# A change to a kernel

A Trainium2 kernel in Tile. Each change is traced through the code before it is run; then its result is given, and at the end why.

## The inputs

From the reference program:

~~~python
kernel_name = 'mk_adj_preln_d4_adj_256_7b1ac9'
~~~

The reference program's inputs, by name, type and shape:

~~~text
x: float32 [128, 128, 256]
adj: float32 [128, 128]
L0_gnn_edge_bias: float32 [128, 256]
L0_gnn_gate_weight: float32 [256, 1]
L0_gnn_bias_gate: float32 [128, 1]
L0_gnn_out_edge_bias: float32 [128, 256]
L0_gnn_out_gate_weight: float32 [256, 1]
L0_gnn_out_bias_gate: float32 [128, 1]
L0_gnn_loop_gate: float32 [256, 1]
L1_gnn_Wqkv: float32 [256, 768]
L1_gnn_Wo: float32 [256, 256]
L2_gnn_W1: float32 [256, 512]
L2_gnn_W2: float32 [512, 1024]
L2_gnn_W3: float32 [1024, 256]
L3_gnn_W1: float32 [512, 256]
L3_gnn_b1: float32 [512]
L3_gnn_g1: float32 [512]
L3_gnn_be1: float32 [512]
L3_gnn_W2: float32 [256, 512]
L3_gnn_b2: float32 [256]
L3_gnn_g2: float32 [256]
L3_gnn_be2: float32 [256]
~~~

## The kernel

This version passes the check below.

~~~python
from contextlib import ExitStack
import concourse.bass as bass
import concourse.tile as tile
from concourse import mybir
from concourse.masks import make_identity
from concourse._compat import with_exitstack
FP = mybir.dt.float32
AF = mybir.ActivationFunctionType
ALU = mybir.AluOpType
AX = mybir.AxisListType
PSUM = bass.MemoryType.PSUM
DRAM = bass.MemoryType.DRAM
P = 128
LN_EPS = 1e-5
BN_EPS = 1e-5
NEG = -1e30
@with_exitstack
def kernel_body(
    ctx: ExitStack,
    tc: tile.TileContext,
    x: bass.AP,
    adj: bass.AP,
    edge_bias: bass.AP,
    gate_weight: bass.AP,
    bias_gate: bass.AP,
    out_edge_bias: bass.AP,
    out_gate_weight: bass.AP,
    out_bias_gate: bass.AP,
    loop_gate: bass.AP,
    Wqkv: bass.AP,
    Wo: bass.AP,
    W1: bass.AP,
    W2: bass.AP,
    W3: bass.AP,
    bW1: bass.AP,
    b1: bass.AP,
    g1: bass.AP,
    be1: bass.AP,
    bW2: bass.AP,
    b2: bass.AP,
    g2: bass.AP,
    be2: bass.AP,
    out: bass.AP,
):
    nc = tc.nc
    B, N, D = x.shape
    G = 4
    NG = B // G
    T = G * N
    DC = D // P
    H1 = W1.shape[1]
    HC1 = H1 // P
    H2 = W2.shape[1]
    HC2 = H2 // P
    F1 = bW1.shape[0]
    FC = F1 // P
    assert N == P and T == 512 and D == 256 and H1 == 512 and B % G == 0
    const = ctx.enter_context(tc.tile_pool(name="const", bufs=1))
    scratch = ctx.enter_context(tc.tile_pool(name="scratch", bufs=1, space=DRAM))
    psum = ctx.enter_context(tc.tile_pool(name="psum", bufs=8, space=PSUM))
    def bank(shape, name):
        return psum.tile(shape, FP, tag="bank", name=name)
    def rows(w):
        return w.rearrange("(c p) f -> p c f", p=P)
    ident = const.tile([P, P], FP, name="ident")
    make_identity(nc, ident)
    adj_sb = const.tile([P, P], FP, name="adj_sb")
    nc.sync.dma_start(adj_sb, adj)
    zs = ExitStack()
    zp = zs.enter_context(tc.tile_pool(name="zp", bufs=2, side="right"))
    ZT = {}
    passA = ExitStack()
    weights = passA.enter_context(tc.tile_pool(name="weights", bufs=1))
    xin = passA.enter_context(tc.tile_pool(name="xin", bufs=4))
    X = {}
    def load_x(g):
        X[g] = xin.tile([P, G, D], FP, tag="x", name=f"x_{g}")
        nc.sync.dma_start(X[g], x[g * G : (g + 1) * G].rearrange("b n d -> n b d"))
    load_x(0)
    w1 = weights.tile([P, DC, H1], FP, name="w1")
    w2 = weights.tile([P, HC1, H2], FP, name="w2")
    w3 = weights.tile([P, HC2, D], FP, name="w3")
    eb = weights.tile([P, D], FP, name="eb")
    oeb = weights.tile([P, D], FP, name="oeb")
    gw = weights.tile([P, 3, D], FP, name="gw")
    gb = const.tile([P, 3], FP, name="gb")
    nhalf = const.tile([P, 8], FP, name="nhalf")
    adjT = const.tile([P, P], FP, name="adjT")
    ain = const.tile([P, P], FP, name="ain")
    aout = const.tile([P, P], FP, name="aout")
    maskb = const.tile([P, P], FP, name="maskb")
    a2T = const.tile([P, P], FP, name="a2T")
    ahT = const.tile([P, P], FP, name="ahT")
    m_qk = weights.tile([P, DC, D], FP, name="m_qk")
    w_vo = weights.tile([P, DC, D], FP, name="w_vo")
    bw1T = weights.tile([P, DC, F1], FP, name="bw1T")
    NV = 3 * FC + 3 * DC
    vecs = const.tile([P, NV], FP, name="vecs")
    stats1 = const.tile([P, FC, NG, 6], FP, name="stats1")
    stats2 = const.tile([P, DC, NG, 6], FP, name="stats2")
    nc.gpsimd.memset(nhalf, -0.5)
    nc.gpsimd.memset(gb, 0.0)
    for i, v in enumerate((gate_weight, out_gate_weight, loop_gate)):
        nc.scalar.dma_start(
            gw[:, i, :], bass.AP(tensor=v.tensor, offset=v.offset, ap=[[0, P], [1, D]])
        )
    nc.scalar.dma_start(gb[:, 0:1], bias_gate)
    nc.scalar.dma_start(gb[:, 1:2], out_bias_gate)
    w = passA.enter_context(tc.tile_pool(name="work", bufs=2))
    small = passA.enter_context(tc.tile_pool(name="small", bufs=4))
    wide1 = w.tile([P, HC2 * T], FP, tag="h2T", name="wide1", bufs=1)
    wide2 = w.tile([P, 3 * HC2 * T // 4], FP, tag="h2s", name="wide2", bufs=1)
    taken = {}
    def part_of(tile_, *shape):
        n = 1
        for k in shape:
            n *= k
        at = taken.get(id(tile_), 0)
        taken[id(tile_)] = at + n
        flat = tile_[:, at : at + n]
        return flat.rearrange("p (a b) -> p a b", a=shape[0]) if len(shape) == 2 else flat
    wqkv, wT = part_of(wide2, DC, 3 * D), part_of(wide2, 3 * DC, D)
    wo = part_of(wide1, DC, D)
    bw1, bw2, bw2t = part_of(wide1, FC, D), part_of(wide1, DC, F1), part_of(wide1, FC, D)
    an, anT, dscr, f = (part_of(wide1, P) for _ in range(4))
    pos = dscr
    vrow = small.tile([NV, P], FP, name="vrow", bufs=1)
    deg = small.tile([P, 4], FP, name="deg", bufs=1)
    dinv = small.tile([P, 1], FP, name="dinv", bufs=1)
    nc.sync.dma_start(wqkv, rows(Wqkv))
    nc.sync.dma_start(wo, rows(Wo))
    nc.sync.dma_start(eb, edge_bias)
    nc.sync.dma_start(oeb, out_edge_bias)
    load_x(1)
    nc.sync.dma_start(w1, rows(W1))
    nc.sync.dma_start(w2, rows(W2))
    load_x(2)
    nc.sync.dma_start(w3, rows(W3))
    nc.sync.dma_start(bw1, rows(bW1))
    nc.sync.dma_start(bw2, rows(bW2))
    at = 0
    for v in (b1, g1, be1, b2, g2, be2):
        k = v.shape[0] // P
        nc.sync.dma_start(vrow[at : at + k, :], v.rearrange("(c p) -> c p", p=P))
        at += k
    def inv_sqrt(dst, src, eps):
        if eps:
            nc.vector.tensor_scalar(dst, src, eps, None, ALU.add)
            src = dst
        nc.gpsimd.tensor_tensor(dst, src, nhalf[:, : dst.shape[1]], ALU.pow)
    BW2T = scratch.tile([P, FC, D], FP, name="BW2T")
    def turned(dst, src, nr, name):
        ncol = src.shape[-1] // P
        for c in range(ncol):
            pt = bank([P, nr, P], f"{name}_{c}")
            for r in range(nr):
                nc.tensor.transpose(pt[:, r, :], src[:, r, c * P : (c + 1) * P], ident)
            nc.scalar.copy(dst[:, c, :].rearrange("p (r q) -> p r q", r=nr), pt)
    pa = bank([P, P], "pa")
    nc.tensor.transpose(pa, adj_sb, ident)
    nc.vector.tensor_copy(adjT, pa)
    for dst, src in ((ain, adj_sb), (aout, adjT)):
        nc.vector.tensor_scalar(pos, src, 0.0, None, ALU.is_gt)
        nc.vector.scalar_tensor_tensor(f, src, 0.0, pos, ALU.min, ALU.add)
        nc.vector.tensor_tensor(dst, f, adj_sb, ALU.mult)
    SETS = {}
    def prepare():
        turned(wT, wqkv, DC, "wqkvT")
        for dst, l0, right, name in (
            (m_qk, 0, wT[:, DC : 2 * DC, :], "pqk"),
            (w_vo, 2 * DC, wo, "pvo"),
        ):
            for i in range(DC):
                pw = bank([P, D], f"{name}_{i}")
                for j in range(DC):
                    nc.tensor.matmul(
                        pw, wT[:, l0 + j, i * P : (i + 1) * P], right[:, j, :],
                        start=(j == 0), stop=(j == DC - 1),
                    )
                nc.scalar.copy(dst[:, i, :], pw)
        yield
        nc.gpsimd.affine_select(
            out=maskb, in_=adj_sb, compare_op=ALU.is_ge, fill=NEG, base=0,
            pattern=[[-1, P]], channel_multiplier=1,
        )
        SETS["q"], SETS["v"] = seven_of(m_qk, "m_qk"), seven_of(w_vo, "w_vo")
        yield
        nc.vector.tensor_tensor(a2T, adjT, adjT, ALU.mult)
        SETS["1"] = seven_of(w1, "w1")
        yield
        SETS["2"] = seven_of(w2, "w2")
        SETS["3"] = seven_of(w3, "w3")
        yield
        turned(bw1T, bw1, FC, "bw1T")
        turned(bw2t, bw2, DC, "bw2T")
        nc.sync.dma_start(BW2T, bw2t)
        yield
        nc.vector.tensor_tensor(an, adj_sb, ident, ALU.add)
        nc.vector.tensor_tensor(anT, adjT, ident, ALU.add)
        nc.vector.tensor_reduce(deg[:, 0:1], anT, AX.X, ALU.add)
        nc.vector.tensor_reduce(deg[:, 1:2], an, AX.X, ALU.add)
        nc.vector.scalar_tensor_tensor(
            dscr, an, 1.0, ident, ALU.mult, ALU.mult, accum_out=deg[:, 2:3]
        )
        nc.vector.tensor_tensor(deg[:, 3:4], deg[:, 0:1], deg[:, 1:2], ALU.add)
        nc.vector.tensor_tensor(deg[:, 3:4], deg[:, 3:4], deg[:, 2:3], ALU.subtract)
        inv_sqrt(dinv, deg[:, 3:4], 0.0)
        nc.vector.tensor_scalar(an, an, dinv, None, ALU.mult)
        ph = bank([P, P], "ph")
        nc.tensor.transpose(ph, an, ident)
        nc.vector.tensor_scalar(ahT, ph, dinv, None, ALU.mult)
        pv = bank([P, NV], "pv")
        nc.tensor.transpose(pv, vrow, ident[:NV, :NV])
        nc.vector.tensor_copy(vecs, pv)
        yield
        SETS["b"] = seven_of(bw1T, "bw1T")
    o1 = 3 * FC
    b1_c, g1_c, be1_c = (vecs[:, i * FC : (i + 1) * FC] for i in range(3))
    b2_c, g2_c, be2_c = (vecs[:, o1 + i * DC : o1 + (i + 1) * DC] for i in range(3))
    LAST = NG - 1
    Z = [scratch.tile([P, FC, T], FP, name=f"z_{g}") for g in range(NG)]
    X3 = [scratch.tile([P, G, D], FP, name=f"x3_{g}") for g in range(NG)]
    def norm(g, layer):
        xt = X[g]
        st = small.tile([P, G, 6], FP, tag="st", name=f"st{layer}_{g}")
        mv = small.tile([P, G, 2], FP, tag="mv", name=f"mv{layer}_{g}")
        for b in range(G):
            nc.vector.bn_stats(st[:, b, :], xt[:, b, :])
        for b in range(G):
            nc.vector.bn_aggr(mv[:, b, :], st[:, b, :])
        rs = small.tile([P, G], FP, tag="rs", name=f"rs{layer}_{g}")
        inv_sqrt(rs, mv[:, :, 1], LN_EPS)
        sh = small.tile([P, G], FP, tag="sh", name=f"sh{layer}_{g}")
        nc.vector.scalar_tensor_tensor(sh, mv[:, :, 0], -1.0, rs, ALU.mult, ALU.mult)
        h = w.tile([P, G, D], FP, tag="h", name=f"h{layer}_{g}", bufs=3)
        for b in range(G):
            nc.scalar.activation(
                h[:, b, :], xt[:, b, :], AF.Relu, bias=sh[:, b : b + 1], scale=rs[:, b : b + 1]
            )
        return h
    def mixed(dst, src, aT, name):
        for c in range(src.shape[-1] // P):
            pm = bank([P, G, P], f"{name}_{c}")
            for b in range(G):
                nc.tensor.matmul(
                    pm[:, b, :], src[:, b, c * P : (c + 1) * P], aT, start=True, stop=True
                )
            nc.vector.tensor_copy(dst[:, c, :], pm.rearrange("p b n -> p (b n)"))
    def quarters(a):
        k, t = a.shape[1] // 2, a.shape[2] // 2
        return a[:, :k, :t], a[:, k:, :t], a[:, :k, t:], a[:, k:, t:]
    def seven_of(b, name):
        b11, b21, b12, b22 = quarters(b)
        extra = weights.tile([P, 3, b.shape[1] // 2, b.shape[2] // 2], FP, name=f"{name}_s")
        t1, t2, t4n = (extra[:, i] for i in range(3))
        nc.gpsimd.tensor_tensor(t1, b12, b11, ALU.subtract)
        nc.gpsimd.tensor_tensor(t2, b22, t1, ALU.subtract)
        nc.gpsimd.tensor_tensor(t4n, b21, t2, ALU.subtract)
        nc.gpsimd.tensor_tensor(b12, b22, b12, ALU.subtract)
        return b11, b21, b22, t4n, t1, t2, b12
    def sums(engine, a, extra, s3=None):
        a11, a12, a21, a22 = a
        s3 = a21 if s3 is None else s3
        s1, s2, s4 = (extra[:, i] for i in range(3))
        engine.tensor_tensor(s1, a21, a22, ALU.add)
        engine.tensor_tensor(s2, s1, a11, ALU.subtract)
        engine.tensor_tensor(s4, a12, s2, ALU.subtract)
        engine.tensor_tensor(s3, a11, a21, ALU.subtract)
        return a11, a12, s4, a22, s1, s2, s3
    def quarters_t(aT):
        return quarters(aT)
    def rows_by_half(a_r, b_r, wide):
        def product(r, pb, first):
            nk = a_r[r].shape[1]
            for rr in range(2):
                for c in range(nk):
                    nc.tensor.matmul(
                        pb[:, rr, :], a_r[r][:, c, rr * P : (rr + 1) * P], b_r[r][:, c, :wide],
                        start=(first and rr == 0 and c == 0), stop=(c == nk - 1),
                        skip_group_check=True,
                    )
        return product
    def columns_by_half(a_r, b_r, j0):
        def product(r, pb, first):
            nk = a_r[r].shape[1]
            for jj in range(2):
                at = (j0 + jj) * P
                for c in range(nk):
                    nc.tensor.matmul(
                        pb[:, jj, :], b_r[r][:, c, at : at + P], a_r[r][:, c, :],
                        start=(first and jj == 0 and c == 0), stop=(c == nk - 1),
                        skip_group_check=True,
                    )
        return product
    def seven(product, put, shape, name):
        def kept(pb, i):
            t = w.tile(shape, FP, tag="kept", name=f"{name}_t{i}", bufs=6)
            nc.scalar.copy(t, pb)
            return t
        px = bank(shape, f"{name}_x")
        product(0, px, True)
        t1 = kept(px, 1)
        yield
        py = bank(shape, f"{name}_y")
        product(1, py, True)
        put((0, 0), py, t1)
        yield
        pz = bank(shape, f"{name}_z")
        product(4, pz, True)
        t5 = kept(pz, 5)
        yield
        product(5, px, False)
        t2 = kept(px, 2)
        yield
        product(2, pz, False)
        put((0, 1), pz, t2)
        yield
        product(6, px, False)
        put((1, 1), px, t5)
        yield
        product(3, px, False)
        put((1, 0), px, None)
        yield
    def layer0(g):
        xt = X[g]
        h = norm(g, 0)
        yield
        gl = small.tile([P, G, 3], FP, tag="gl", name=f"gl_{g}")
        gs = w.tile([P, D], FP, tag="gs", name=f"gs_{g}", bufs=1)
        for b in range(G):
            for i in range(3):
                nc.vector.scalar_tensor_tensor(
                    gs, h[:, b, :], 1.0, gw[:, i, :], ALU.mult, ALU.mult,
                    accum_out=gl[:, b, i : i + 1],
                )
            if b == 1:
                yield
        nc.vector.tensor_tensor(gl, gl, gb[:, None, :].to_broadcast([P, G, 3]), ALU.add)
        gt = small.tile([P, G, 3], FP, tag="gt", name=f"gt_{g}")
        nc.scalar.activation(gt, gl, AF.Sigmoid)
        yield
        um = w.tile([P, 2, G, D], FP, tag="um", name=f"m_{g}", bufs=1)
        bias = um[:, 0]
        cmb, cmbT = (
            um[:, 1, 2 * k : 2 * k + 2, :].rearrange("p a (b n) -> p (a b) n", n=P) for k in range(2)
        )
        for b in range(G):
            nc.scalar.activation(bias[:, b, :], eb, AF.Copy, scale=gt[:, b, 0:1])
            nc.scalar.activation(cmb[:, b, :], ain, AF.Copy, scale=gt[:, b, 0:1])
            nc.vector.scalar_tensor_tensor(
                cmb[:, b, :], aout, gt[:, b, 1:2], cmb[:, b, :], ALU.mult, ALU.add
            )
            nc.vector.scalar_tensor_tensor(
                cmb[:, b, :], ident, gt[:, b, 2:3], cmb[:, b, :], ALU.mult, ALU.add
            )
        yield
        for b in range(G):
            nc.vector.scalar_tensor_tensor(
                bias[:, b, :], oeb, gt[:, b, 1:2], bias[:, b, :], ALU.mult, ALU.add
            )
        pc = bank([P, G, P], f"pc_{g}")
        for b in range(G):
            nc.tensor.transpose(pc[:, b, :], cmb[:, b, :], ident)
        nc.vector.tensor_copy(cmbT, pc)
        yield
        for q in range(G // 2):
            pm = bank([P, 2, D], f"pm_{g}_{q}")
            for r in range(2):
                b = 2 * q + r
                nc.tensor.matmul(pm[:, r, :], cmbT[:, b, :], h[:, b, :], start=True, stop=True)
            half = slice(2 * q, 2 * q + 2)
            nc.vector.tensor_tensor(bias[:, half, :], pm, bias[:, half, :], ALU.add)
        yield
        nc.vector.scalar_tensor_tensor(xt, bias, 0.0, xt, ALU.max, ALU.add)
        yield
    def layer1(g):
        xt = X[g]
        h = norm(g, 1)
        yield
        hT = w.tile([P, DC, T], FP, tag="dT", name=f"hT_{g}", bufs=2)
        for c in range(DC):
            pt = bank([P, G, P], f"pt_{g}_{c}")
            for b in range(G):
                nc.tensor.transpose(pt[:, b, :], h[:, b, c * P : (c + 1) * P], ident)
            nc.scalar.copy(hT[:, c, :], pt.rearrange("p b n -> p (b n)"))
        ex = w.tile([P, 4, 1, T // 2], FP, tag="ex", name=f"hs_{g}", bufs=2)
        hs = sums(nc.vector, quarters_t(hT), ex, ex[:, 3])
        yield
        qv = w.tile([P, 2, DC, 2, D], FP, tag="qv", name=f"qv_{g}", bufs=1)
        def product(r, pb, first):
            nc.tensor.matmul(
                pb[:, 0, :], SETS["q"][r][:, 0, :], hs[r][:, 0, :],
                start=first, stop=True, skip_group_check=True,
            )
            for rr in range(2):
                nc.tensor.matmul(
                    pb[:, 1, rr * P : (rr + 1) * P], hs[r][:, 0, rr * P : (rr + 1) * P],
                    SETS["v"][r][:, 0, :], start=False, stop=True, skip_group_check=True,
                )
        def put(ij, pb, other):
            dst = qv[:, ij[0], ij[1]]
            if other is None:
                nc.scalar.copy(dst, pb)
            else:
                nc.vector.tensor_tensor(dst, pb, other, ALU.add)
        yield from seven(product, put, [P, 2, D], f"pqv_{g}")
        def v_of(b):
            return qv[:, b // 2, :, 1, (b % 2) * P : (b % 2 + 1) * P]
        ps = bank([P, G, P], f"ps_{g}")
        for b in range(G):
            for c in range(DC):
                nc.tensor.matmul(
                    ps[:, b, :], qv[:, b // 2, c, 0, (b % 2) * P : (b % 2 + 1) * P],
                    hT[:, c, b * P : (b + 1) * P],
                    start=(c == 0), stop=(c == DC - 1),
                )
        p = w.tile([P, G, P], FP, tag="p", name=f"p_{g}", bufs=1)
        nc.vector.scalar_tensor_tensor(
            p, ps, 1.0 / D**0.5, maskb[:, None, :].to_broadcast([P, G, P]), ALU.mult, ALU.add
        )
        nmax = small.tile([P, G], FP, tag="nmax", name=f"nmax_{g}")
        nc.vector.tensor_reduce(nmax, p, AX.X, ALU.max, negate=True)
        psumr = small.tile([P, G], FP, tag="psumr", name=f"psumr_{g}")
        for b in range(G):
            nc.scalar.activation(
                p[:, b, :], p[:, b, :], AF.Exp, bias=nmax[:, b : b + 1],
                accum_out=psumr[:, b : b + 1],
            )
        rsum = small.tile([P, G], FP, tag="rsum", name=f"rsum_{g}")
        nc.vector.reciprocal(rsum, psumr)
        yield
        pp = bank([P, G, P], f"pp_{g}")
        for b in range(G):
            nc.tensor.transpose(pp[:, b, :], p[:, b, :], ident)
        pT = w.tile([P, G, P], FP, tag="pT", name=f"pT_{g}", bufs=1)
        nc.vector.tensor_copy(pT, pp)
        yield
        for q in range(G // 2):
            py = bank([P, 2, D], f"py_{g}_{q}")
            for r in range(2):
                b = 2 * q + r
                nc.tensor.matmul(py[:, r, :], pT[:, b, :], v_of(b), start=True, stop=True)
            for r in range(2):
                b = 2 * q + r
                nc.vector.scalar_tensor_tensor(
                    xt[:, b, :], py[:, r, :], rsum[:, b : b + 1], xt[:, b, :], ALU.mult, ALU.add
                )
        yield
        h = norm(g, 2)
        yield
        mT = w.tile([P, DC, T], FP, tag="dT", name=f"mT_{g}", bufs=2)
        mixed(mT, h, a2T, f"pm2_{g}")
        ex = w.tile([P, 3, 1, T // 2], FP, tag="ex", name=f"ms_{g}", bufs=2)
        ms = sums(nc.vector, quarters_t(mT), ex)
        yield
        u = w.tile([P, G, H1], FP, tag="um", name=f"u_{g}", bufs=1)
        def put(ij, pb, other):
            i, j = ij
            dst = u[:, 2 * i : 2 * i + 2, j * H1 // 2 : (j + 1) * H1 // 2]
            if other is None:
                nc.scalar.activation(dst, pb, AF.Relu)
            else:
                nc.vector.tensor_tensor(dst, pb, other, ALU.add)
                nc.scalar.activation(dst, dst, AF.Relu)
        yield from seven(
            rows_by_half(ms, SETS["1"], H1 // 2), put, [P, 2, H1 // 2], f"pu_{g}"
        )
        uT = w.tile([P, HC1, T], FP, tag="uT", name=f"uT_{g}", bufs=1)
        mixed(uT, u, a2T, f"pmu_{g}")
        ex = w.tile([P, 3, HC1 // 2, T // 2], FP, tag="us", name=f"us_{g}", bufs=1)
        US[g] = sums(nc.vector, quarters_t(uT), ex)
        yield
    def layer2(g):
        xt, us = X[g], US[g]
        h2T = w.tile([P, HC2, T], FP, tag="h2T", name=f"h2T_{g}", bufs=1)
        a11, a12, a21, a22 = quarters_t(h2T)
        ex = w.tile([P, 3, HC2 // 2, T // 2], FP, tag="h2s", name=f"h2s_{g}", bufs=1)
        h2s = (a11, a12, ex[:, 2], a22, ex[:, 0], ex[:, 1], a21)
        def wide(q):
            def put(ij, pb, other):
                i, j = ij
                j = j * HC2 // 2 + 2 * q
                dst = h2T[:, j : j + 2, i * T // 2 : (i + 1) * T // 2]
                if other is None:
                    nc.scalar.activation(dst, pb, AF.Relu)
                    mine = slice(2 * q, 2 * q + 2)
                    sums(
                        nc.vector if q else nc.gpsimd,
                        [a[:, mine] for a in (a11, a12, a21, a22)], ex[:, :, mine],
                    )
                else:
                    nc.vector.tensor_tensor(dst, pb, other, ALU.add)
                    nc.scalar.activation(dst, dst, AF.Relu)
            return seven(
                columns_by_half(us, SETS["2"], 2 * q), put, [P, 2, T // 2], f"p2_{g}_{q}"
            )
        s = w.tile([P, G, D], FP, tag="qv", name=f"s_{g}", bufs=1)
        def put_s(ij, pb, other):
            i, j = ij
            dst = s[:, 2 * i : 2 * i + 2, j * P : (j + 1) * P]
            if other is None:
                nc.scalar.copy(dst, pb)
            else:
                nc.vector.tensor_tensor(dst, pb, other, ALU.add)
        yield from wide(0)
        late = wide(1)
        for _ in range(6):
            yield next(late)
        third = seven(rows_by_half(h2s, SETS["3"], P), put_s, [P, 2, P], f"p3_{g}")
        yield next(third)
        yield from late
        yield from third
        for q in range(G // 2):
            pr = bank([P, 2, D], f"pr_{g}_{q}")
            nc.tensor.matmul(pr, a2T, s[:, 2 * q : 2 * q + 2, :], start=True, stop=True)
            nc.vector.tensor_tensor(
                xt[:, 2 * q : 2 * q + 2, :], pr, xt[:, 2 * q : 2 * q + 2, :], ALU.add
            )
        nc.gpsimd.dma_start(X3[g], xt)
        yield
    def layer3(g):
        h = norm(g, 3)
        yield
        gT = w.tile([P, DC, T], FP, tag="dT", name=f"gT_{g}", bufs=2)
        mixed(gT, h, ahT, f"pg_{g}")
        ex = w.tile([P, 3, 1, T // 2], FP, tag="ex", name=f"gs_{g}", bufs=2)
        gs = sums(nc.gpsimd, quarters_t(gT), ex)
        yield
        z = ZT[g] = [zp.tile([P, 2, T], FP, tag="z", name=f"zo_{g}_{j}") for j in range(2)]
        done = []
        def put(ij, pb, other):
            i, j = ij
            dst = z[j][:, :, i * T // 2 : (i + 1) * T // 2]
            if other is None:
                nc.scalar.copy(dst, pb)
            else:
                nc.vector.tensor_tensor(dst, pb, other, ALU.add)
            done.append(j)
            if done.count(j) == 2:
                for jj in range(2):
                    nc.vector.bn_stats(stats1[:, 2 * j + jj, g, :], z[j][:, jj, :])
                if g != LAST:
                    nc.sync.dma_start(Z[g][:, 2 * j : 2 * j + 2, :], z[j])
        yield from seven(columns_by_half(gs, SETS["b"], 0), put, [P, 2, T // 2], f"pz_{g}")
    TURN = "CCBCABBCDABCBBCABDDCBADCDDBDCDCBACBBCACACCCbBCBBCBCBBCBCBCBd"
    US = {}
    AHEAD = 3
    def part(f, g):
        return f(g) if 0 <= g < NG else iter(())
    FILL = "apaapaaaaBBABBBBBBBpBABBBApBABBpABBpABBABB"
    stream = {"a": layer0(0), "p": prepare(), "B": layer1(0), "A": part(layer0, 1)}
    for k in FILL:
        next(stream[k])
    assert all(next(stream[k], k) == k for k in "aAB")
    bs, ds = part(layer1, 1), stream["p"]
    next(bs)
    for g in range(NG):
        if g + AHEAD < NG:
            load_x(g + AHEAD)
        stream = {
            "A": part(layer0, g + 2), "B": bs, "C": layer2(g), "D": ds,
            "b": part(layer1, g + 2), "d": layer3(g),
        }
        for k in TURN:
            next(stream[k], None)
        assert all(next(stream[k], k) == k for k in "ABCD")
        bs, ds = stream["b"], stream["d"]
    for _ in ds:
        pass
    passA.close()
    def bn_affine(stats, nch, gam, bet, name, bias=None):
        mv = const.tile([P, nch, 2], FP, name=f"mv_{name}")
        for j in range(nch):
            nc.vector.bn_aggr(mv[:, j, :], stats[:, j].rearrange("p g s -> p (g s)"))
        mean = mv[:, :, 0]
        if bias is not None:
            mean = const.tile([P, nch], FP, name=f"mean_{name}")
            nc.vector.tensor_tensor(mean, mv[:, :, 0], bias, ALU.add)
        sc = const.tile([P, nch], FP, name=f"sc_{name}")
        inv_sqrt(sc, mv[:, :, 1], BN_EPS)
        nc.vector.tensor_tensor(sc, sc, gam, ALU.mult)
        sh = const.tile([P, nch], FP, name=f"sh_{name}")
        nc.vector.tensor_tensor(sh, mean, sc, ALU.mult)
        nc.vector.tensor_tensor(sh, bet, sh, ALU.subtract)
        if bias is not None:
            part = const.tile([P, nch], FP, name=f"part_{name}")
            nc.vector.tensor_tensor(part, bias, sc, ALU.mult)
            nc.vector.tensor_tensor(sh, sh, part, ALU.add)
        return sc, sh
    keep = ctx.enter_context(tc.tile_pool(name="keep", bufs=1, reuse_waits="tile"))
    O = [keep.tile([P, DC, T], FP, name=f"o_{g}") for g in range(NG)]
    EARLY = 6
    x3p = ctx.enter_context(tc.tile_pool(name="x3p", bufs=EARLY, reuse_waits="tile"))
    zin = zs.enter_context(
        tc.tile_pool(name="zin", bufs=3, side="right", reuse_waits="tile")
    )
    bw2T = keep.tile([P, FC, D], FP, name="bw2T")
    nc.scalar.dma_start(bw2T, BW2T)
    ORDER = [LAST, *range(LAST)]
    AT_ONCE = 3
    R = {}
    def load_z(n):
        z = zin.tile([P, FC, T], FP, tag="zi", name=f"zi_{ORDER[n]}")
        nc.sync.dma_start(z, Z[ORDER[n]])
        ZT[ORDER[n]] = [z[:, j, :] for j in range(FC)]
    def load_x3(g, pool, tag):
        R[g] = pool.tile([P, G, D], FP, tag=tag, name=f"x3i_{g}")
        nc.gpsimd.dma_start(R[g], X3[g])
    for n in range(1, 1 + AT_ONCE):
        load_z(n)
    sc1, sh1 = bn_affine(stats1, FC, g1_c, be1_c, "bn1", b1_c)
    ZT[LAST] = [z[:, jj, :] for z in ZT[LAST] for jj in range(2)]
    for n, g in enumerate(ORDER):
        z = ZT[g]
        for j in range(FC):
            nc.scalar.activation(
                z[j], z[j], AF.Relu,
                bias=sh1[:, j : j + 1], scale=sc1[:, j : j + 1],
            )
        for i in range(DC):
            po = bank([P, T], f"po_{g}_{i}")
            for j in range(FC):
                nc.tensor.matmul(
                    po, bw2T[:, j, i * P : (i + 1) * P], z[j],
                    start=(j == 0), stop=(j == FC - 1),
                )
            nc.vector.tensor_scalar(O[g][:, i, :], po, b2_c[:, i : i + 1], None, ALU.add)
            nc.vector.bn_stats(stats2[:, i, g, :], O[g][:, i, :])
        if n + 1 + AT_ONCE < NG:
            load_z(n + 1 + AT_ONCE)
        if n % 4 == 3 and n // 4 < EARLY:
            load_x3(n // 4, x3p, "x3")
    zs.close()
    late = ctx.enter_context(tc.tile_pool(name="late", bufs=9, reuse_waits="tile"))
    def load_later(g):
        load_x3(g, *((late, "x3l") if EARLY <= g < EARLY + 9 or g % 5 > 1 else (x3p, "x3")))
    for g in range(EARLY, EARLY + 9):
        load_later(g)
    sc2, sh2 = bn_affine(stats2, DC, g2_c, be2_c, "bn2")
    for g in range(NG):
        x3 = R[g]
        for i in range(DC):
            nc.scalar.activation(
                O[g][:, i, :], O[g][:, i, :], AF.Identity,
                bias=sh2[:, i : i + 1], scale=sc2[:, i : i + 1],
            )
        for q in range(G // 2):
            pt = bank([P, 2, D], f"pto_{g}_{q}")
            for r in range(2):
                b = 2 * q + r
                for i in range(DC):
                    nc.tensor.transpose(
                        pt[:, r, i * P : (i + 1) * P], O[g][:, i, b * P : (b + 1) * P], ident
                    )
            half = slice(2 * q, 2 * q + 2)
            nc.vector.tensor_tensor(x3[:, half, :], pt, x3[:, half, :], ALU.add)
            at = g * G + 2 * q
            nc.sync.dma_start(out[at : at + 2].rearrange("b n d -> n b d"), x3[:, half, :])
        if g + EARLY + 9 < NG:
            load_later(g + EARLY + 9)
_INS = [
    "x", "adj", "L0_gnn_edge_bias", "L0_gnn_gate_weight", "L0_gnn_bias_gate",
    "L0_gnn_out_edge_bias", "L0_gnn_out_gate_weight", "L0_gnn_out_bias_gate",
    "L0_gnn_loop_gate", "L1_gnn_Wqkv", "L1_gnn_Wo", "L2_gnn_W1", "L2_gnn_W2",
    "L2_gnn_W3", "L3_gnn_W1", "L3_gnn_b1", "L3_gnn_g1", "L3_gnn_be1", "L3_gnn_W2",
    "L3_gnn_b2", "L3_gnn_g2", "L3_gnn_be2",
]
_OUTS = [((128, 128, 256), "float32")]
def kernel(**inputs):
    import numpy as _np
    import concourse.bacc as _bacc
    import concourse.tile as _tile
    from concourse import mybir as _mybir
    from concourse.bass_utils import run_bass_kernel_spmd as _run
    nc = _bacc.Bacc("TRN2", target_bir_lowering=False, num_devices=1)
    arrays, args = {}, []
    for name in _INS:
        a = _np.ascontiguousarray(inputs[name])
        arrays[f"in_{name}_dram"] = a
        args.append(nc.dram_tensor(f"in_{name}_dram", a.shape, _mybir.dt.from_np(a.dtype), kind="ExternalInput").ap())
    for i, (shape, dtype) in enumerate(_OUTS):
        dt = _mybir.dt.from_np(_np.dtype(dtype))
        args.append(nc.dram_tensor(f"out_{i}_dram", shape, dt, kind="ExternalOutput").ap())
    with _tile.TileContext(nc) as tc:
        kernel_body(tc, *args)
    r = _run(nc, [arrays], core_ids=[0])
    got = tuple(r.results[0][f"out_{i}_dram"] for i in range(len(_OUTS)))
    return got[0]
~~~

## The check

Each version is built for the chip and then run in the instruction-level simulator with its race detector on. The run must end, and the outputs must be finite and agree with the reference within bounds. A version can fail by a data race, a semaphore race, a deadlock, NaN or inf, wrong values, a read of memory that it has not written, or a refusal by the build. The simulator fills memory that was never written with NaN and refuses most reads of bytes that still belong to an earlier tile. Tile gives a tile its slot at its first write; tiles of one tag take their slots in the order in which the code first writes them, while other ready work may be reordered; a deadlock over slots is found when the kernel is built. The race detector takes semaphore waits and drains, with what follows from them, as order. Queue order serves between TensorE's matmuls and transposes, except in the row-tile case below; on another engine it does not order a compute instruction's write after an earlier compute instruction's read, whatever the distance. It also counts as data races, when nothing orders them, two engines on one PSUM bank and 32-partition quadrant, reads included; two matmuls from different row tiles of one tiling mode into one bank and quadrant; and two Pool instructions in which different Q7 cores both read or both write the same 16 partitions, the cores being counted from each operand's start partition. A wait on an engine's compute instruction covers its earlier compute instructions. Most reads of SBUF or PSUM bytes last written under another tensor's name are refused, padding included.

## Change 1, to the kernel above

~~~diff
--- before.py
+++ after.py
@@ -148,7 +148,26 @@
             nc.vector.tensor_scalar(dst, src, eps, None, ALU.add)
             src = dst
         nc.gpsimd.tensor_tensor(dst, src, nhalf[:, : dst.shape[1]], ALU.pow)
+    def quarters(a):
+        k, t = a.shape[1] // 2, a.shape[2] // 2
+        return a[:, :k, :t], a[:, k:, :t], a[:, :k, t:], a[:, k:, t:]
+    def set_of(b, extra):
+        b11, b21, b12, b22 = quarters(b)
+        return b11, b21, b22, extra[:, 2], extra[:, 0], extra[:, 1], b12
+    def seven_of(b, name, extra=None):
+        b11, b21, b12, b22 = quarters(b)
+        if extra is None:
+            extra = weights.tile([P, 3, b.shape[1] // 2, b.shape[2] // 2], FP, name=f"{name}_s")
+        operands = set_of(b, extra)
+        t4n, t1, t2 = operands[3:6]
+        nc.gpsimd.tensor_tensor(t1, b12, b11, ALU.subtract)
+        nc.gpsimd.tensor_tensor(t2, b22, t1, ALU.subtract)
+        nc.gpsimd.tensor_tensor(t4n, b21, t2, ALU.subtract)
+        nc.gpsimd.tensor_tensor(b12, b22, b12, ALU.subtract)
+        return operands
     BW2T = scratch.tile([P, FC, D], FP, name="BW2T")
+    BW2S = scratch.tile([P, 3, FC // 2, D // 2], FP, name="BW2S")
+    bw2s = bw1[:, :3, :].rearrange("p a (b c) -> p a b c", b=FC // 2)
     def turned(dst, src, nr, name):
         ncol = src.shape[-1] // P
         for c in range(ncol):
@@ -193,6 +212,8 @@
         yield
         turned(bw1T, bw1, FC, "bw1T")
         turned(bw2t, bw2, DC, "bw2T")
+        seven_of(bw2t, "bw2t", bw2s)
+        nc.sync.dma_start(BW2S, bw2s)
         nc.sync.dma_start(BW2T, bw2t)
         yield
         nc.vector.tensor_tensor(an, adj_sb, ident, ALU.add)
@@ -229,35 +250,25 @@
         for b in range(G):
             nc.vector.bn_aggr(mv[:, b, :], st[:, b, :])
         rs = small.tile([P, G], FP, tag="rs", name=f"rs{layer}_{g}")
-        inv_sqrt(rs, mv[:, :, 1], LN_EPS)
+        nc.gpsimd.tensor_scalar(rs, mv[:, :, 1], LN_EPS, None, ALU.add)
+        nc.gpsimd.tensor_tensor(rs, rs, nhalf[:, :G], ALU.pow)
         sh = small.tile([P, G], FP, tag="sh", name=f"sh{layer}_{g}")
-        nc.vector.scalar_tensor_tensor(sh, mv[:, :, 0], -1.0, rs, ALU.mult, ALU.mult)
+        nc.gpsimd.tensor_scalar(sh, mv[:, :, 0], -1.0, None, ALU.mult)
+        nc.gpsimd.tensor_tensor(sh, sh, rs, ALU.mult)
         h = w.tile([P, G, D], FP, tag="h", name=f"h{layer}_{g}", bufs=3)
         for b in range(G):
             nc.scalar.activation(
                 h[:, b, :], xt[:, b, :], AF.Relu, bias=sh[:, b : b + 1], scale=rs[:, b : b + 1]
             )
         return h
-    def mixed(dst, src, aT, name):
+    def mixed(dst, src, aT, name, evict):
         for c in range(src.shape[-1] // P):
             pm = bank([P, G, P], f"{name}_{c}")
             for b in range(G):
                 nc.tensor.matmul(
                     pm[:, b, :], src[:, b, c * P : (c + 1) * P], aT, start=True, stop=True
                 )
-            nc.vector.tensor_copy(dst[:, c, :], pm.rearrange("p b n -> p (b n)"))
-    def quarters(a):
-        k, t = a.shape[1] // 2, a.shape[2] // 2
-        return a[:, :k, :t], a[:, k:, :t], a[:, :k, t:], a[:, k:, t:]
-    def seven_of(b, name):
-        b11, b21, b12, b22 = quarters(b)
-        extra = weights.tile([P, 3, b.shape[1] // 2, b.shape[2] // 2], FP, name=f"{name}_s")
-        t1, t2, t4n = (extra[:, i] for i in range(3))
-        nc.gpsimd.tensor_tensor(t1, b12, b11, ALU.subtract)
-        nc.gpsimd.tensor_tensor(t2, b22, t1, ALU.subtract)
-        nc.gpsimd.tensor_tensor(t4n, b21, t2, ALU.subtract)
-        nc.gpsimd.tensor_tensor(b12, b22, b12, ALU.subtract)
-        return b11, b21, b22, t4n, t1, t2, b12
+            evict(dst[:, c, :], pm.rearrange("p b n -> p (b n)"))
     def sums(engine, a, extra, s3=None):
         a11, a12, a21, a22 = a
         s3 = a21 if s3 is None else s3
@@ -292,9 +303,9 @@
                         skip_group_check=True,
                     )
         return product
-    def seven(product, put, shape, name):
+    def seven(product, put, shape, name, pool=None):
         def kept(pb, i):
-            t = w.tile(shape, FP, tag="kept", name=f"{name}_t{i}", bufs=6)
+            t = (pool or w).tile(shape, FP, tag="kept", name=f"{name}_t{i}", bufs=6)
             nc.scalar.copy(t, pb)
             return t
         px = bank(shape, f"{name}_x")
@@ -382,7 +393,8 @@
             pt = bank([P, G, P], f"pt_{g}_{c}")
             for b in range(G):
                 nc.tensor.transpose(pt[:, b, :], h[:, b, c * P : (c + 1) * P], ident)
-            nc.scalar.copy(hT[:, c, :], pt.rearrange("p b n -> p (b n)"))
+            evict = nc.vector.tensor_copy if c else nc.scalar.copy
+            evict(hT[:, c, :], pt.rearrange("p b n -> p (b n)"))
         ex = w.tile([P, 4, 1, T // 2], FP, tag="ex", name=f"hs_{g}", bufs=2)
         hs = sums(nc.vector, quarters_t(hT), ex, ex[:, 3])
         yield
@@ -449,7 +461,7 @@
         h = norm(g, 2)
         yield
         mT = w.tile([P, DC, T], FP, tag="dT", name=f"mT_{g}", bufs=2)
-        mixed(mT, h, a2T, f"pm2_{g}")
+        mixed(mT, h, a2T, f"pm2_{g}", nc.scalar.copy)
         ex = w.tile([P, 3, 1, T // 2], FP, tag="ex", name=f"ms_{g}", bufs=2)
         ms = sums(nc.vector, quarters_t(mT), ex)
         yield
@@ -466,7 +478,7 @@
             rows_by_half(ms, SETS["1"], H1 // 2), put, [P, 2, H1 // 2], f"pu_{g}"
         )
         uT = w.tile([P, HC1, T], FP, tag="uT", name=f"uT_{g}", bufs=1)
-        mixed(uT, u, a2T, f"pmu_{g}")
+        mixed(uT, u, a2T, f"pmu_{g}", nc.vector.tensor_copy)
         ex = w.tile([P, 3, HC1 // 2, T // 2], FP, tag="us", name=f"us_{g}", bufs=1)
         US[g] = sums(nc.vector, quarters_t(uT), ex)
         yield
@@ -485,7 +497,7 @@
                     nc.scalar.activation(dst, pb, AF.Relu)
                     mine = slice(2 * q, 2 * q + 2)
                     sums(
-                        nc.vector if q else nc.gpsimd,
+                        nc.vector,
                         [a[:, mine] for a in (a11, a12, a21, a22)], ex[:, :, mine],
                     )
                 else:
@@ -522,9 +534,9 @@
         h = norm(g, 3)
         yield
         gT = w.tile([P, DC, T], FP, tag="dT", name=f"gT_{g}", bufs=2)
-        mixed(gT, h, ahT, f"pg_{g}")
+        mixed(gT, h, ahT, f"pg_{g}", nc.vector.tensor_copy)
         ex = w.tile([P, 3, 1, T // 2], FP, tag="ex", name=f"gs_{g}", bufs=2)
-        gs = sums(nc.gpsimd, quarters_t(gT), ex)
+        gs = sums(nc.vector, quarters_t(gT), ex)
         yield
         z = ZT[g] = [zp.tile([P, 2, T], FP, tag="z", name=f"zo_{g}_{j}") for j in range(2)]
         done = []
@@ -547,26 +559,27 @@
     AHEAD = 3
     def part(f, g):
         return f(g) if 0 <= g < NG else iter(())
-    FILL = "apaapaaaaBBABBBBBBBpBABBBApBABBpABBpABBABB"
-    stream = {"a": layer0(0), "p": prepare(), "B": layer1(0), "A": part(layer0, 1)}
-    for k in FILL:
-        next(stream[k])
-    assert all(next(stream[k], k) == k for k in "aAB")
-    bs, ds = part(layer1, 1), stream["p"]
-    next(bs)
-    for g in range(NG):
-        if g + AHEAD < NG:
-            load_x(g + AHEAD)
-        stream = {
-            "A": part(layer0, g + 2), "B": bs, "C": layer2(g), "D": ds,
-            "b": part(layer1, g + 2), "d": layer3(g),
-        }
-        for k in TURN:
-            next(stream[k], None)
-        assert all(next(stream[k], k) == k for k in "ABCD")
-        bs, ds = stream["b"], stream["d"]
-    for _ in ds:
-        pass
+    with tc.manual_schedule():
+        FILL = "apaapaaaaBBABBBBBBBpBABBBApBABBpABBpABBABB"
+        stream = {"a": layer0(0), "p": prepare(), "B": layer1(0), "A": part(layer0, 1)}
+        for k in FILL:
+            next(stream[k])
+        assert all(next(stream[k], k) == k for k in "aAB")
+        bs, ds = part(layer1, 1), stream["p"]
+        next(bs)
+        for g in range(NG):
+            if g + AHEAD < NG:
+                load_x(g + AHEAD)
+            stream = {
+                "A": part(layer0, g + 2), "B": bs, "C": layer2(g), "D": ds,
+                "b": part(layer1, g + 2), "d": layer3(g),
+            }
+            for k in TURN:
+                next(stream[k], None)
+            assert all(next(stream[k], k) == k for k in "ABCD")
+            bs, ds = stream["b"], stream["d"]
+        for _ in ds:
+            pass
     passA.close()
     def bn_affine(stats, nch, gam, bet, name, bias=None):
         mv = const.tile([P, nch, 2], FP, name=f"mv_{name}")
@@ -589,54 +602,90 @@
         return sc, sh
     keep = ctx.enter_context(tc.tile_pool(name="keep", bufs=1, reuse_waits="tile"))
     O = [keep.tile([P, DC, T], FP, name=f"o_{g}") for g in range(NG)]
-    EARLY = 6
+    EARLY, LATE = 4, 11
     x3p = ctx.enter_context(tc.tile_pool(name="x3p", bufs=EARLY, reuse_waits="tile"))
     zin = zs.enter_context(
         tc.tile_pool(name="zin", bufs=3, side="right", reuse_waits="tile")
     )
+    zw = zs.enter_context(tc.tile_pool(name="zw", bufs=2, side="right", reuse_waits="tile"))
     bw2T = keep.tile([P, FC, D], FP, name="bw2T")
     nc.scalar.dma_start(bw2T, BW2T)
+    bw2s = keep.tile([P, 3, FC // 2, D // 2], FP, name="bw2s_late")
+    nc.scalar.dma_start(bw2s, BW2S)
+    BW2R = set_of(bw2T, bw2s)
     ORDER = [LAST, *range(LAST)]
     AT_ONCE = 3
     R = {}
     def load_z(n):
         z = zin.tile([P, FC, T], FP, tag="zi", name=f"zi_{ORDER[n]}")
         nc.sync.dma_start(z, Z[ORDER[n]])
-        ZT[ORDER[n]] = [z[:, j, :] for j in range(FC)]
+        ZT[ORDER[n]] = [z[:, :FC // 2, :], z[:, FC // 2 :, :]]
     def load_x3(g, pool, tag):
         R[g] = pool.tile([P, G, D], FP, tag=tag, name=f"x3i_{g}")
         nc.gpsimd.dma_start(R[g], X3[g])
+    def second(g):
+        zl, zr = ZT[g]
+        ex = zw.tile([P, 2, FC // 2, T // 2], FP, tag="zs", name=f"zs_{g}")
+        a11, a21, a12, a22 = (z[:, :, i * T // 2 : (i + 1) * T // 2] for z in (zl, zr) for i in range(2))
+        s1, s2 = ex[:, 0], ex[:, 1]
+        a_r = a11, a12, a12, a22, s1, s2, a21
+        for j in range(FC):
+            z = ZT[g][j // 2][:, j % 2, :]
+            nc.scalar.activation(
+                z, z, AF.Relu, bias=sh1[:, j : j + 1], scale=sc1[:, j : j + 1],
+            )
+            yield
+        nc.vector.tensor_tensor(s1, a21, a22, ALU.add)
+        nc.vector.tensor_tensor(a21, a11, a21, ALU.subtract)
+        nc.vector.tensor_tensor(s2, s1, a11, ALU.subtract)
+        yield
+        def product(r, pb, first):
+            for c in range(FC // 2):
+                nc.tensor.matmul(
+                    pb, BW2R[r][:, c, :], a_r[r][:, c, :],
+                    start=(first and c == 0), stop=(c == FC // 2 - 1), skip_group_check=True,
+                )
+            if r == 1:
+                nc.vector.tensor_tensor(a12, a12, s2, ALU.subtract)
+        done = []
+        def put(ij, pb, other):
+            i, j = ij
+            dst = O[g][:, j, i * T // 2 : (i + 1) * T // 2]
+            if other is None:
+                nc.scalar.copy(dst, pb)
+            else:
+                nc.vector.tensor_tensor(dst, pb, other, ALU.add)
+            done.append(j)
+            if done.count(j) == 2:
+                nc.vector.bn_stats(stats2[:, j, g, :], O[g][:, j, :])
+        yield from seven(product, put, [P, T // 2], f"po_{g}", zw)
     for n in range(1, 1 + AT_ONCE):
         load_z(n)
     sc1, sh1 = bn_affine(stats1, FC, g1_c, be1_c, "bn1", b1_c)
-    ZT[LAST] = [z[:, jj, :] for z in ZT[LAST] for jj in range(2)]
+    PREPARE = FC + 1
+    now = second(LAST)
+    for _ in range(PREPARE + 1):
+        next(now)
     for n, g in enumerate(ORDER):
-        z = ZT[g]
-        for j in range(FC):
-            nc.scalar.activation(
-                z[j], z[j], AF.Relu,
-                bias=sh1[:, j : j + 1], scale=sc1[:, j : j + 1],
-            )
-        for i in range(DC):
-            po = bank([P, T], f"po_{g}_{i}")
-            for j in range(FC):
-                nc.tensor.matmul(
-                    po, bw2T[:, j, i * P : (i + 1) * P], z[j],
-                    start=(j == 0), stop=(j == FC - 1),
-                )
-            nc.vector.tensor_scalar(O[g][:, i, :], po, b2_c[:, i : i + 1], None, ALU.add)
-            nc.vector.bn_stats(stats2[:, i, g, :], O[g][:, i, :])
+        then = second(ORDER[n + 1]) if n + 1 < NG else iter(())
+        for _ in range(PREPARE):
+            next(now)
+            next(then, None)
+        next(then, None)
+        for _ in now:
+            pass
+        now = then
         if n + 1 + AT_ONCE < NG:
             load_z(n + 1 + AT_ONCE)
         if n % 4 == 3 and n // 4 < EARLY:
             load_x3(n // 4, x3p, "x3")
     zs.close()
-    late = ctx.enter_context(tc.tile_pool(name="late", bufs=9, reuse_waits="tile"))
+    late = ctx.enter_context(tc.tile_pool(name="late", bufs=LATE, reuse_waits="tile"))
     def load_later(g):
-        load_x3(g, *((late, "x3l") if EARLY <= g < EARLY + 9 or g % 5 > 1 else (x3p, "x3")))
-    for g in range(EARLY, EARLY + 9):
+        load_x3(g, *((x3p, "x3") if g % (EARLY + LATE) < EARLY else (late, "x3l")))
+    for g in range(EARLY, EARLY + LATE):
         load_later(g)
-    sc2, sh2 = bn_affine(stats2, DC, g2_c, be2_c, "bn2")
+    sc2, sh2 = bn_affine(stats2, DC, g2_c, be2_c, "bn2", b2_c)
     for g in range(NG):
         x3 = R[g]
         for i in range(DC):
@@ -656,8 +705,8 @@
             nc.vector.tensor_tensor(x3[:, half, :], pt, x3[:, half, :], ALU.add)
             at = g * G + 2 * q
             nc.sync.dma_start(out[at : at + 2].rearrange("b n d -> n b d"), x3[:, half, :])
-        if g + EARLY + 9 < NG:
-            load_later(g + EARLY + 9)
+        if g + EARLY + LATE < NG:
+            load_later(g + EARLY + LATE)
 _INS = [
     "x", "adj", "L0_gnn_edge_bias", "L0_gnn_gate_weight", "L0_gnn_bias_gate",
     "L0_gnn_out_edge_bias", "L0_gnn_out_gate_weight", "L0_gnn_out_bias_gate",
~~~

### Trace

1. The hunks in order.
 - `quarters`, `seven_of` move up, `seven_of` with an optional `extra`; `set_of` is new; new DRAM `BW2S`; `bw2s` is a view of `bw1` inside `wide1`.
 - `prepare` adds `seven_of(bw2t, ...)` and a DMA to `BW2S`.
 - `norm`: `rs`, `sh` move to gpsimd.
 - `mixed` takes `evict`; `seven` takes `pool`; the hT copy, `sums` in layers 2 and 3 change engine.
 - The fill and the group loop go under `with tc.manual_schedule():`; `FILL` and `TURN` keep their text.
 - Tail: `EARLY, LATE = 4, 11`, pool `zw` (tags "zs", "kept"), generator `second`, seven products with `BW2R`, bias `b2_c` moved into `bn_affine`.

2. `bw2s = bw1[:, :3, :]` viewed as [P,3,2,128]. With FC=4, D=256, the quarters of `bw2t` [P,4,256] are [P,2,128], so shapes agree. Does it overwrite `bw1` while needed? The only reader, `turned(bw1T, bw1, ...)`, is traced just above, and Tile tracks that write-after-read. `BW2T` goes out after `b12` is changed in place, which `set_of(bw2T, bw2s)` expects as its last operand. Closed.

3. `norm` on gpsimd: `mv`, `rs`, `sh`, `nhalf` are SBUF, so the rule in the Trainium skill's PSUM page against GpSimd is not touched. `rs = (var+eps)^-0.5`, `sh = -mean*rs`; values unchanged. Each Pool instruction reads its own partitions, starting at 0 for all operands. Closed.

4. `evict` is `nc.scalar.copy` or `nc.vector.tensor_copy`, both able to read PSUM. The sums on vector have SBUF inputs at partition 0. Closed.

5. `second`, operands. `a11, a21, a12, a22` come from `zl` halves i=0,1, then `zr` halves. `s1=a21+a22`, `a21=a11-a21`, `s2=s1-a11`; after product 1 `a12=a12-s2`, which serves as operand 2. Products run 0,1,4,5,2,6,3, so old `a12` is read at r=1 and the new one only at r=2. Correct algebra. The dropped `b2` returns as `bn_affine(..., b2_c)`: mean+b2, and `sh + b2*sc`; it matches the old normalisation. Closed.

6. Space in the tail, bytes per partition. const: eight 512-byte matrices 4096, stats 3072+1536, small ones about 480, so 9184. keep: 32*4096+4096+3072=138240. x3p 16384; zin 3*8192=24576; zw 2*4096+6*1024=14336; zp 8192. Total 210912, against about 208 KiB. It fits. After `zs.close()`, late is 45056: 208864. Fits.

7. The schedule hunk. Does written order satisfy slots, now that the block asks for a manual schedule? A tile's first write needs a slot whose former tile has had all its accessors, so in written order none of those accessors may stand behind that write on the same engine. Steps: layer0 has 7 (4 first writes `um`, 7 last reads it). Layer1 has 22: 1 norm, 2 hT, 3–9 seven, 10 ps, 11 pp, 12 py, 13 norm, 14 mT, 15–21 seven, 22 uT.

8. `TURN` walked: C1 C2 B2 C3 A1 B3 B4 C4 D2 A2 B5 C5 B6 B7 C6 A3 B8 D3 D4 C7 B9 A4 D5 C8 D6 D7 B10 D8 C9 D9 C10 B11 A5 C11 B12 B13 C12 A6 C13 A7 C14 C15 C16 b1 B14 C17 B15 B16 ... B22 d1. `um`: A4..A7, then u from B16 to B22, no overlap. `qv`: B4..B12, then `s` C16..C22. `ex`, `dT` (two slots): B2's tiles are finished by B10 and D2's by D9, both before B14; B14's by B21. `h2T`, `us`: `us` is rewritten at B22, after C15. `x`: `load_x(g+3)` takes the slot of g-1, finished at the earlier d1. The steady turn holds.

9. `FILL` walked: "apaapaaaa" is a1 p1 a2 a3 p2 a4 a5 a6 a7. "BBABBBBBBBp" is B1 B2 A1 B3..B9 p3. "BABBBAp" is B10 A2 B11 B12 B13 A3 p4. "BABBp" is B14 A4 B15 B16 p5. "ABBp" is A5 B17 B18 p6. Then A6 B19 B20 A7 B21 B22. The counts 7 and 22 match the assert.

10. Is `um` safe there? A is layer0(1). At A4 it executes `um = w.tile([P, 2, G, D], FP, tag="um", name=f"m_{g}", bufs=1)` and writes `bias` and `cmb`. Then B16 runs `put((0, 0), py, t1)`: `nc.vector.tensor_tensor(dst, pb, other, ALU.add)`, the first write of `u_0`, also `tag="um"`, `bufs=1`. The slot still belongs to `m_1`, whose accessors at A5 (oeb accumulation on vector, transposes), A6 and A7 (`scalar_tensor_tensor(xt, bias, ...)`) are written later.

11. Does anything else close that? In the earlier version other ready work could be reordered, so A5–A7 could run ahead of B16's write. If written order is kept, the vector queue has B16's write ahead of A5's vector work; the Trainium skill says the VectorE queue is strict FIFO. B16 waits for A7, and A7 stands behind B16: a cycle on one engine. What `manual_schedule` does internally is not printed; its name and the removal of any other ordering device point to written order.

12. Remaining slots in FILL: `h` has three slots with a1, B1, A1, B13 each released in time; `p6` finishes with `wide1` before C2 of turn 0 writes `h2T`. These close.

13. Forecast: data values, space and operands hold. The one fault is the `um` slot in `FILL`, met on every schedule that keeps written order, and found when the kernel is built as a deadlock over slots. The remaining doubt is whether the manual block still lets ready work move past B16.

Verdict before the run: it deadlocks (chance of passing: 14 in 100).

### Result

The version deadlocked.

~~~text
DeadlockException: Deadlock detected!
Tile pc_1_612 (needed by I-613, InstMatmult from kernel.py::374) is waiting for a slot of tag 'bank' of pool 'psum' (bufs=8); all of that tag's slots are held by bw1T_0_574, bw1T_1_580, bw2T_0_586, bw2T_1_590, bw2T_2_594, bw2T_3_598, pu_0_x_564, pu_0_y_569.
Tile u_0_563 (needed by I-572, InstTensorTensor from kernel.py::475) is waiting for a slot of tag 'um' of pool 'work' (bufs=1); all of that tag's slots are held by m_1_546.
If the tiles on a line above must be live at the same time, raise bufs= for their tag or give some of them another tag.
  line 733, in kernel: with _tile.TileContext(nc) as tc:
~~~

## Trying a fix

Steps 10 and 11 found it: u_0_563 (I-572, the step B16 addition) waits for `um`, held by m_1_546, whose uses A5 to A7 are written later. The full bank list, with pc_1_612 of A5, follows from that stall. `FILL` must place A7 before B16.

~~~diff
--- before.py
+++ after.py
@@ -561,5 +561,5 @@
         return f(g) if 0 <= g < NG else iter(())
     with tc.manual_schedule():
-        FILL = "apaapaaaaBBABBBBBBBpBABBBApBABBpABBpABBABB"
+        FILL = "apaapaaaaBBABBBBBBBpBABBBApBABAAABpBBpBBBB"
         stream = {"a": layer0(0), "p": prepare(), "B": layer1(0), "A": part(layer0, 1)}
         for k in FILL:
~~~

The last uses of `m_1` now stand before the first write of `u_0`, so one `um` slot suffices in written order. The string still has 7 steps of A, 22 of B and 6 of p, and p keeps its place relative to B, so every operand set is ready as before. No space is added. The risk is a fault in `TURN` or in the new tail that this deadlock hid. Chance of passing: 83 in 100.

The patched version passed the check.

The run confirms that the block `with tc.manual_schedule():` can stay once A5, A6 and A7 stand before B16; the patched version was not run on a chip. It cures the fault: no check is touched, and the change is kept. It gives up the written interleaving of those three steps with B16 to B20. Giving `um` two slots would take 8192 more bytes per partition; the pools open during the fill already take more than 208,000 of about 212,800, so that would not fit without freeing space elsewhere. The tail was tested only together with the rest.

## Why change 1 failed

The deciding rule is the one in step 7: a slot frees only after its tile's last accessor, so where written order is kept on an engine, none of those accessors may be written behind the next tile's first write into that slot on the same engine. Before the change nothing pinned the order, and A5 to A7, as other ready work, could move ahead of the stalled B16. That freedom protected a `FILL` whose text the change leaves alone.

On a chip. The build stops while the instructions are being ordered, so no program exists and nothing reaches a chip.

The trace in hindsight. Steps 10 and 11 decided it, and they hold on the `um` pair. Step 11 is false in "the removal of any other ordering device": the change only wraps the fill and the loop, and `FILL` and `TURN` stay. Its premise of written order was a guess, since the body of `manual_schedule` is not printed. The deadlock supports it, and so does the patched version, which passes with nothing altered but the order in `FILL`; that settles the doubt in step 13. Step 12's "Remaining slots in FILL" tests `h` and `wide1` alone and never counts `bank`.

To carry over. When a change pins instructions to written order, walk that order for each tag, counting its slots, and check that no use, read or write, of the tile whose slot is to be reused is written behind the new tile's first write on the same engine.
